# A change to a kernel

A Trainium2 kernel in Tile. Each change is traced through the code before it is run; then its result is given, and at the end why.

## The inputs

From the reference program:

~~~python
kernel_name = 'mk_gnn_ffn_d1_gnn_r16_04af3c'
~~~

The reference program's inputs, by name, type and shape:

~~~text
x: float32 [3125, 256]
src: int32 [100000]
dst: int32 [100000]
edge_type_4: int32 [100000]
L0_gnn_weights: float32 [4, 4, 256, 256]
L0_gnn_roots: float32 [4, 256, 256]
L0_gnn_biases: float32 [4, 256]
L0_gnn_ln_gamma: float32 [4, 256]
L0_gnn_ln_beta: float32 [4, 256]
L0_ffn_gamma: float32 [256]
L0_ffn_beta: float32 [256]
L0_ffn_Wr: float32 [256, 8]
L0_ffn_br: float32 [8]
L0_ffn_W1: float32 [8, 256, 512]
L0_ffn_b1: float32 [8, 512]
L0_ffn_W2: float32 [8, 512, 256]
L0_ffn_b2: float32 [8, 256]
~~~

## The kernel

This version passes the check below. Parts that the changes do not touch are left out, as marked.

~~~python
import math
from contextlib import ExitStack, contextmanager
import concourse.bass as bass
import concourse.tile as tile
from concourse import mybir
from concourse.bass import ds
from concourse.masks import make_identity
from concourse._compat import with_exitstack
F32 = mybir.dt.float32
F16 = mybir.dt.float16
I32 = mybir.dt.int32
U32 = mybir.dt.uint32
U8 = mybir.dt.uint8
AF = mybir.ActivationFunctionType
ALU = mybir.AluOpType
AX = mybir.AxisListType
PSUM = bass.MemoryType.PSUM
DRAM = bass.MemoryType.DRAM
P = 128
N, D, E, R, DEPTH = 3125, 256, 100000, 4, 4
NT = (N + P - 1) // P
NROW = NT * P
PAD = NROW - N
NSLOT = (E + P - 1) // P
NEXP, HID = 8, 512
EPS = 1e-5
WIN = 24
SCALE = 64.0
WS, XS, HS = 512.0, 16.0, 4.0
WCOL = 4 * HID + 8 * D
WC0 = NT * 2 * D // NEXP
CH = 4096
# ... lines 33 to 40 stand in the diff
NKEY = R * NT
def expected_dst(k):
    u = min(1.0, k / E)
    return PAD + N * u * u, 2 * N * u * math.sqrt(max(u * (1 - u), 0.0) / E)
# ... lines 45 to 51 stand in the diff
HSB = 4
SOURCES = [*range(NDT, NT - 4), *reversed(range(NDT)), *range(NT - 4, NT)]
LATE = 3
FILL_BY, DENSE_BY, SPARE = 0.78, (1.0, .95, .95, .95), (0, 0.12, 0.12, 0)
GR = 16
NS = P // GR
ABUFS = 4
OB, OBUFS = HSB // 2, 3
YC, YB, LAG, WB = 5, 3, 2, 4
PB, PF, PD, PA, PW, PL = 0, 20, 20, 0, 20, 20
AHEAD = 6
def plan_blocks():
    best = {PAD: (0.0, None)}
    for v in range(PAD, ND):
        u = [E * math.sqrt(min(1.0, (k - PAD) / N)) for k in range(v, v + BWMAX + 1)]
        cum = [k - u[0] for k in u]
        most, least = ([k + d * 5 * math.sqrt(k) for k in cum] for d in (1, -1))
        first = int(u[0] - 5 * math.sqrt(u[0] * (1 - u[0] / E))) // P
        for w in range(1, min(BWMAX, P - v % P) + 1):
            m = max(0, min(-(-(int(most[w]) + GR) // P), T0 + 1 - max(first, 0)))
            runs = []
            for i in range(m):
                a, b = 0, w
                while i and a < w - 1 and most[a + 1] + GR <= P * i:
                    a += 1
                while i and b > a + 1 and least[b - 1] >= P * (i + 1):
                    b -= 1
                runs.append((a, b))
            c = best[v][0] + sum(RUN_COST + 0.07 * (b - a) for a, b in runs) + 0.2
            if v + w not in best or c < best[v + w][0]:
                best[v + w] = c, (v, w, runs)
    blocks, v = [], ND
    while v > PAD:
        blocks.append(best[v][1])
        v = blocks[-1][0]
    return blocks[::-1]
RUN_COST = 0.25
BLOCKS = plan_blocks()
NB = len(BLOCKS)
NQ = sum(len(m) for _, _, m in BLOCKS)
NQG = (NQ + P - 1) // P
NGR = T0 * P // GR
NBG = (NB + P - 1) // P
FILL = [(b, i) for b in reversed(range(NB)) for i in range(len(BLOCKS[b][2]))]
RUNS = [BLOCKS[b][2][i] for b, i in FILL]
def plan_windows():
# ... lines 98 to 108 stand in the diff
@with_exitstack
def body(ctx, tc, x, src, dst, etype, gw, groot, gbias, ggam, gbet,
         fgam, fbet, wr, br, w1, b1, w2, b2, tile_lo, block_v, pair_b, pair_v, pair_i, out):
    nc = tc.nc
    dram = ctx.enter_context(tc.tile_pool(name="dram", bufs=1, space=DRAM))
    xds = [dram.tile([NROW, D], F32, name=f"xd{i}") for i in range(DEPTH + 1)]
    tabs = [dram.tile([NROW, 2 * D], F16, name=f"tab{i}") for i in range(DEPTH)]
    const = ctx.enter_context(tc.tile_pool(name="const", bufs=1))
    ident = const.tile([P, P], F32, name="ident")
    make_identity(nc, ident)
    ident_h = const.tile([P, P], F16, name="ident_h")
    nc.vector.tensor_copy(ident_h, ident)
    nc.scalar.preload_act_table_set("natural_log_exp_and_others")
    iota_s = const.tile([P, P, HSB], F16, name="iota_s")
    nc.gpsimd.iota(iota_s, pattern=[[1, P], [0, HSB]], base=0, channel_multiplier=0, allow_small_or_imprecise_dtypes=True)
    ones_h = const.tile([P, P], F16, name="ones_h")
    nc.vector.memset(ones_h, 1.0)
    one_f = const.tile([P, P], F32, name="one_f")
    nc.vector.memset(one_f, 1.0)
    inv = const.tile([P, NT, R], F32, name="inv")
    okc = const.tile([P, 6], F32, name="okc")
    rvec = const.tile([P, 2, D], F32, name="rvec")
    wrs = const.tile([P, 2, NEXP], F32, name="wrs")
    b1s = const.tile([P, NEXP, 4], F32, name="b1s")
    brs = const.tile([P, NEXP], F32, name="brs")
    tv = const.tile([P, NT, 8], F32, name="tv")
    ti = const.tile([P, NT, 8], U32, name="ti")
    xtab = dram.tile([NROW, 2 * D], F16, name="xtab")
    badi = const.tile([1, 1], I32, name="badi")
# ... lines 138 to 142 left out
    otab = dram.tile([P, (NPAIR + OB - 1) // OB, R * WIN, HSB], F16, name="otab")
# ... lines 144 to 159 left out
    def load_x(t, j):
        if j == 0:
            nc.gpsimd.memset(t, 0.0)
        a = PAD if j == 0 else 0
        nc.sync.dma_start(t[a:], x[j * P + a - PAD:(j + 1) * P - PAD, :])
    def layernorm(pool, z, src_ap, tag, gam, bet, twice=False):
# ... lines 166 to 176 left out
        nc.scalar.activation(y, a, AF.Exp, scale=-0.5)
# ... lines 178 to 180 left out
        if gam is None:
            nc.vector.tensor_scalar(z, src_ap, mv[:, 0:1], b, op0=ALU.subtract, op1=ALU.mult)
            return
        nc.vector.scalar_tensor_tensor(z, src_ap, mv[:, 0:1], gam, op0=ALU.subtract, op1=ALU.mult)
        nc.vector.scalar_tensor_tensor(z, z, b, bet, op0=ALU.mult, op1=ALU.add)
    def load_split(pool, stage, l, into):
# ... lines 187 to 189 left out
        for i, a in enumerate((gbias, ggam, gbet)):
            nc.sync.dma_start(vec[:, i, :], row_bcast(a[l], D))
        yield
        for i in range(2):
# ... lines 194 to 196 left out
            yield
        for r in (R, *range(R)):
            for h in range(2):
                t = stage.tile([P, D], F32, tag="ex", name="wst")
                nc.sync.dma_start(t, (gw[l, r] if r < R else groot[l])[h * P:(h + 1) * P, :])
                nc.scalar.activation(wt[:, 0, r, h], t, AF.Copy, scale=WG)
                nc.vector.scalar_tensor_tensor(wt[:, 1, r, h], t, WG, wt[:, 0, r, h], op0=ALU.mult, op1=ALU.subtract)
                k = (l * (R + 1) + r) * 2 + h
                nc.scalar.activation(t, t, AF.Square, accum_out=wgq[:, k:k + 1])
                yield
    def put_x(y, j, l, to):
        hl = to[:, j]
        order["a"] = nc.scalar.activation(hl[:, :D], y, AF.Copy, scale=SCALE)
        nc.vector.scalar_tensor_tensor(hl[:, D:], y, SCALE, hl[:, :D], op0=ALU.mult, op1=ALU.subtract)
        nc.sync.dma_start(tabs[l][j * P:(j + 1) * P], hl)
    def load_layer(pool, l):
# ... lines 213 to 217 left out
        for i, a in enumerate((gbias, ggam, gbet)):
            nc.scalar.dma_start(vec[:, i, :], row_bcast(a[l], D))
        return wt, vec
    def route_tile(pool, ps, tag, x1, j):
        xn = pool.tile([P, D], F32, tag="rx", name="xn", bufs=2)
        layernorm(pool, xn, x1, "e", rvec[:, 0], rvec[:, 1], True)
        for _ in range(3):
            yield
        hl = pool.tile([P, 2 * D], F16, tag="rh", name="hlx", bufs=2)
        nc.scalar.activation(hl[:, :D], xn, AF.Copy, scale=XS)
        nc.vector.scalar_tensor_tensor(hl[:, D:], xn, XS, hl[:, :D], op0=ALU.mult, op1=ALU.subtract)
        nc.sync.dma_start(xtab[j * P:(j + 1) * P], hl)
        pt = ps.tile([P, 2, P], F32, tag=tag, name="ptx")
# ... lines 231 to 233 left out
        nc.scalar.activation(xT[:], pt[:], AF.Copy)
        for _ in range(2):
            yield
# ... lines 237 to 243 left out
        yield
    def in_order(key, ins):
        if key in order:
            tc.add_manual_dep(ins.ins, order[key].ins.name,
                              mybir.DependencyInfo(mybir.DependencyClass.NoSync, mybir.DependencyReason.DATA),
                              reason="tiles in order")
    def finish_tile(pool, ps, l, j, agg, wt, vec, isc, between=None, routes=None,
                    xhl=None, to=None, tags=("pt", 1, "po", 2)):
# ... lines 252 to 259 left out
        yield
        pt = ps.tile([P, 4, P], F32, tag=tags[0], name="pt", bufs=tags[1])
        pr = pt[:, 2:4, :].rearrange("p a b -> p (a b)")
        if xhl is None:
# ... lines 264 to 266 left out
            nc.scalar.activation(xT[:], pt[:, 0:2], AF.Copy)
        else:
            ph = pt[:, 0:2, :].rearrange("p a b -> p (a b)").bitcast(F16).rearrange("p (a b) -> p a b", b=P)
            for h in range(4):
                i = nc.tensor.transpose(ph[:, h], xhl[:, j, h * P:(h + 1) * P], ident_h)
# ... lines 272 to 274 left out
            nc.scalar.activation(xT, ph.rearrange("p (a b) n -> p a b n", a=2), AF.Copy)
            got = [agg(r) for r in range(2)]
        po = [ps.tile([P, 2, D], F32, tag=tags[2], name="po", bufs=tags[3]) for _ in range(2)]
        def product(o, lhs, r):
            for h in range(2):
                for k, (a, b) in enumerate(((0, 0), (0, 1), (1, 0))):
# ... lines 281 to 285 left out
        if xhl is None:
# ... lines 287 to 292 left out
        else:
            product(pr, lambda h, a: xT[:, a, h], R)
            for r in range(R):
                product(po[r // 2][:, r % 2], got[r], r)
                if r + 2 < R:
                    got.append(agg(r + 2))
                if between and r < R - 1:
                    between()
            nc.vector.scalar_tensor_tensor(acc, pr, 1.0 / (SCALE * WG), vec[:, 0], op0=ALU.mult, op1=ALU.add)
# ... lines 302 to 304 left out
        yield
        z = pool.tile([P, D], F32, tag="z", name="z")
        layernorm(pool, z, acc, "g", vec[:, 1], vec[:, 2])
        yield
        ex = pool.tile([P, D], F32, tag="ex", name="ex")
        nc.scalar.activation(ex, z, AF.Relu, scale=-1.0)
        nc.scalar.activation(ex, ex, AF.Exp, scale=-1.0)
        yield
# ... lines 313 to 315 left out
        yield
# ... lines 317 to 322 left out
        yield
        if l == DEPTH - 1:
            if routes:
                routes[1].append(route_tile(routes[0], ps, "pg", y, j))
            else:
                yield from route_tile(pool, ps, "pt", y, j)
    def count_rows(ps, j, row):
        pc = ps.tile([P, R], F32, tag="pt", name="pc", bufs=1)
        for r in range(R):
            nc.tensor.matmul(pc[:, r:r + 1], row(r), one_f[0:1, 0:1], start=True, stop=True)
        nc.vector.tensor_scalar(inv[:, j, :], pc[:, :], 1.0, None, op0=ALU.max)
        nc.vector.reciprocal(inv[:, j, :], inv[:, j, :])
    fast = ctx.enter_context(ExitStack())
    gat = fast.enter_context(tc.tile_pool(name="gat", bufs=1))
    parts = [(gat if i else const).tile([P, NT, 2 * D], F16, name=f"xhl{i}") for i in range(2)]
    xhl = parts[0]
    wall0 = parts[0].rearrange("p a d -> p (a d)").rearrange("p (e c) -> p e c", e=NEXP)
    code = const.tile([P, NPAIR, 2], F16, name="code")
    gsrc = const.tile([P, NSLOT - T0], I32, name="gsrc")
    offs = const.tile([1, (NPAIR + 2) // 3, 4], U8, name="offs")
    nc.vector.memset(offs, 0.0)
    iota_b = {}
    for w in range(1, BWMAX + 1):
        iota_b[w] = gat.tile([P, NKEY, w], F16, name=f"iota_b{w}")
        nc.gpsimd.iota(iota_b[w], pattern=[[1, NKEY], [NKEY, w]], base=0, channel_multiplier=0,
# ... lines 348 to 350 left out
    with tc.tile_pool(name="prep", bufs=1) as prep, tc.tile_pool(name="pps", bufs=2, space=PSUM) as pps:
        raws = []
        G = NSLOT // P
        for name, a, pad in (("d", dst, 0), ("s", src, 0), ("r", etype, 200)):
# ... lines 355 to 363 left out
            raws.append(raw)
# ... lines 365 to 375 left out
        for c, d in cuts:
            if c == 0:
                nc.sync.dma_start(xall[PAD:, 0], x[0:P - PAD])
            a = max(c, 1)
            nc.sync.dma_start(xall[:, a:d], x[a * P - PAD:d * P - PAD].rearrange("(j p) d -> p j d", p=P))
# ... lines 381 to 386 left out
        def columns(raw, col, add):
# ... lines 388 to 390 left out
            else:
                nc.scalar.activation(rf, raw, AF.Copy)
            rfs.append(rf)
            for g in range(0, 7, 4):
# ... lines 395 to 400 left out
                nc.scalar.activation(col[:, g * P:(g + w) * P], pt[:, :w, :].rearrange("p a b -> p (a b)"), AF.Copy)
        columns(raws[0], cd, PAD)
# ... lines 403 to 407 left out
        for i in range(NS):
            pb = pps.tile([P, 512], F32, tag="pb", name="pb", bufs=4)
            nc.tensor.matmul(pb[:, :T0], sel[:, i], cdh[:, :T0], start=True, stop=True)
            for g in range(NBG):
                junk = prep.tile([P, T0], F16, tag="junk", name="junk", bufs=2)
                k, h = divmod(i, 2)
                if h:
                    nc.scalar.activation(junk, pb[:, :T0], AF.Sign, bias=bh[:, g:g + 1], scale=-1.0,
# ... lines 416 to 419 left out
        columns(raws[1], cs_i, PAD)
# ... lines 421 to 437 left out
        for g in range(NBG):
            eq = prep.tile([P, NQG * P], F16, tag="eq", name="eq", bufs=NBG)
            nc.vector.tensor_scalar(eq, pbr, bid[:, g:g + 1], None, op0=ALU.is_equal)
            eqs.append(eq)
# ... lines 442 to 456 left out
        for c, d in cuts:
# ... lines 458 to 463 left out
            nc.scalar.activation(y, a, AF.Exp, scale=-0.5)
# ... lines 465 to 469 left out
            for j in range(c, d):
                if j % 5 in (1, 3):
                    nc.vector.tensor_scalar(xall[:, j], xall[:, j], mv[:, j, 0:1], b[:, j - c:j - c + 1],
                                            op0=ALU.subtract, op1=ALU.mult)
                else:
                    nc.scalar.activation(xall[:, j], xall[:, j], AF.Identity, bias=a[:, j - c:j - c + 1],
                                         scale=b[:, j - c:j - c + 1])
            nc.scalar.activation(xhl[:, c:d, :D], xall[:, c:d], AF.Copy, scale=SCALE)
            nc.vector.scalar_tensor_tensor(xhl[:, c:d, D:], xall[:, c:d], SCALE, xhl[:, c:d, :D],
                                           op0=ALU.mult, op1=ALU.subtract)
            stored = nc.sync.dma_start(tabs[0][c * P:d * P].rearrange("(j p) d -> p j d", p=P), xhl[:, c:d])
# ... lines 481 to 483 left out
        cds = cd[:, T0:NSLOT].rearrange("p (q two) -> p q two", two=2)
        pb = pps.tile([P, 512], F32, tag="pb", name="pb", bufs=4)
        nc.tensor.matmul(pb[:, :NPAIR], sel0, cds[:, :, 0], start=True, stop=True)
        lo = prep.tile([P, NPAIR], F32, name="lo")
        nc.scalar.dma_start(lo, row_bcast(tile_lo, NPAIR))
        off = prep.tile([P, NPAIR], F32, name="off")
        nc.vector.tensor_sub(off, pb[:, :NPAIR], lo)
        nc.vector.tensor_scalar(off, off, 0.0, float(SEGW - WIN), op0=ALU.max, op1=ALU.min)
        for i in range(3):
            nc.vector.tensor_copy(offs[:, :(NPAIR + 2 - i) // 3, i], off[0:1, i::3])
        nc.vector.tensor_add(off, off, lo)
        rel = prep.tile([P, NPAIR, 2], F32, name="rel")
        nc.vector.tensor_sub(rel, cds, off[:, :, None].to_broadcast([P, NPAIR, 2]))
        nc.vector.scalar_tensor_tensor(code, cr[:, T0:NSLOT].rearrange("p (q two) -> p q two", two=2), float(WIN), rel,
                                       op0=ALU.mult, op1=ALU.add)
        last = E - (NSLOT - 1) * P
        ok = prep.tile([P, NPAIR, 2], F32, name="ok")
        nc.vector.tensor_scalar(ok, rel, 0.0, None, op0=ALU.is_ge)
        nc.vector.scalar_tensor_tensor(ok, rel, float(WIN), ok, op0=ALU.is_lt, op1=ALU.mult)
        nok = prep.tile([P, 2], F32, name="nok")
        nc.vector.memset(nok, 0.0)
        okf = ok.rearrange("p q two -> p (q two)")
        nc.vector.tensor_reduce(nok[:, 0:1], okf[:, :2 * NPAIR - 1], axis=AX.X, op=ALU.add)
        nc.vector.tensor_copy(nok[:last, 1:2], okf[:last, 2 * NPAIR - 1:])
        nc.vector.tensor_reduce(okc[:, 0:1], nok, axis=AX.X, op=ALU.add)
        with tc.issue_after(stored.ins):
            nc.sync.dma_start(csr, cs_i)
            nc.sync.dma_start(cdr[0], cd)
            nc.sync.dma_start(cdr[1], cr)
# ... lines 513 to 523 stand in the diff
        weights = {}
# ... lines 525 to 530 stand in the diff
            def one_hots(q):
                nonlocal qc, qh, hs
                a, b = RUNS[q]
                w = b - a
                if q % P == 0:
                    g = q // P
                    qr = aux.tile([P, P], F32, tag="qr", name="qr", bufs=2)
                    nc.gpsimd.indirect_dma_start(out=qr, out_offset=None, in_=ctab,
                                                 in_offset=bass.IndirectOffsetOnAxis(ap=ki[:, g:g + 1], axis=0))
                    nc.vector.tensor_scalar(qr, qr, pv[:, 0, g:g + 1], None, op0=ALU.subtract)
                    pt = fps.tile([P, P], F32, tag="pt", name="pt", bufs=1)
                    nc.tensor.transpose(pt, qr, ident)
                    qi = aux.tile([P, 2, P], I32, tag="qi", name="qi", bufs=1)
                    nc.vector.tensor_copy(qi[:, 0], pt)
                    nc.vector.tensor_scalar(qi[:, 1], qi[:, 0], 7, None, op0=ALU.arith_shift_right)
                    nc.vector.tensor_scalar(qi[:, 0], qi[:, 0], P - 1, None, op0=ALU.bitwise_and)
                    qh = aux.tile([P, P], F16, tag="qh", name="qh", bufs=1)
                    nc.scalar.activation(qh, qi[:, 0], AF.Copy)
                    qc = aux.tile([P, P], F32, tag="qc", name="qc", bufs=1)
                    nc.vector.tensor_scalar(qc, qi[:, 1], 30000.0, -30000.0, op0=ALU.min, op1=ALU.max)
                if q % HSB == 0:
                    hs = aux.tile([P, P, HSB], F16, tag="o", name="hs", bufs=2 + -(-AHEAD // HSB))
                    nc.vector.tensor_tensor(hs, iota_s, qh[:, None, q % P:q % P + HSB].to_broadcast([P, P, HSB]),
                                            op=ALU.is_equal)
                hk = aux.tile([P, NKEY, w], F16, tag="hk", name="hk", bufs=AHEAD + 2)
                nc.vector.tensor_scalar(hk, iota_b[w], qc[:, q % P:q % P + 1], None, op0=ALU.is_equal)
                ahead[q] = hs[:, :, q % HSB], hk
            q = 0
# ... lines 559 to 566 stand in the diff
                cols = cnts[j][:, :, k:k + w]
                if m == 0:
                    nc.scalar.activation(cols, iota_b[w], AF.Copy, scale=0.0, saturate=False)
                    continue
                pa = fps.tile([P, NKEY, w], F32, tag="pd", name="pa", bufs=3)
                for i, (a, b) in enumerate(runs):
                    while made is None or made < min(q + AHEAD, NQ - 1):
                        made = 0 if made is None else made + 1
                        one_hots(made)
                    nc.tensor.matmul(pa[:, :, a:b], *ahead.pop(q), start=i == 0, stop=i == m - 1)
                    q += 1
                    if i < m - 1:
                        yield 1
# ... lines 580 to 606 stand in the diff
                return given[r][:, :, s, c0:] if given else cnts[j][:, r * NT + s, c0:]
            given = None if j in cnts else early.pop(j, None) or load_group(adjp, j, w)
            looks = []
            for k in range(w):
# ... lines 611 to 617 stand in the diff
                        c = part * D + h * P
                        nc.tensor.matmul(pd[:, r - r0, h], xhl[:, s, c:c + P], counts(r, s),
# ... lines 620 to 629 stand in the diff
                yield "begun"
            for r0 in range(0, R, step):
                pd = begun.get(r0) or fps.tile([P, step, 2, n], F32, tag="pd", name="pd", bufs=3)
                for r in range(r0, r0 + step):
                    for h in range(2):
                        yield from products(pd, r, r0, h, SOURCES[-LATE:] if r0 in begun and h == 0 else SOURCES)
# ... lines 636 to 647 stand in the diff
            if c < 2:
                a, t3 = w1[e, c * P:(c + 1) * P, :], t.rearrange("p (k c) -> p k c", k=1)
                nc.sync.dma_start(t, a)
            else:
                a, t3 = w2[e, (c - 2) * 2 * P:(c - 1) * 2 * P, :], t.rearrange("p (k c) -> p k c", k=2)
                nc.sync.dma_start(t3, a.rearrange("(k p) o -> p k o", p=P))
            o = aux.tile([P, 1024], F16, tag="bgo", name="bgo")
            o4 = o.rearrange("p (k s c) -> p k s c", s=2, k=1 if c < 2 else 2)
            nc.scalar.activation(o4[:, :, 0], t3, AF.Copy, scale=WS)
            nc.vector.scalar_tensor_tensor(o4[:, :, 1], t3, WS, o4[:, :, 0], op0=ALU.mult, op1=ALU.subtract)
            nc.sync.dma_start(wtab[:, e, c * 1024:(c + 1) * 1024], o)
            nc.scalar.activation(t, t, AF.Square, accum_out=wsq[:, c // 2, 2 * e + c % 2:2 * e + c % 2 + 1])
        def weight_load(aux, e):
            nc.sync.dma_start(wall0[:, e], wtab[:, e, :WC0])
        spare = [(weight_chunk, i) for i in range(4 * NEXP)]
# ... lines 663 to 671 stand in the diff
                for _ in w.pop(0):
                    pass
        @contextmanager
        def sooner(n):
# ... lines 676 to 682 stand in the diff
            more = load_split(wl, fw, l + 1, weights) if 0 < l < DEPTH - 1 else iter(())
            xhl, nxt = parts[l % 2], parts[1 - l % 2]
            work = []
# ... lines 686 to 692 stand in the diff
                    oo = held["o"] = gbp.tile([P, R * WIN, HSB], F16, tag="oo", name="oo", bufs=OBUFS)
                    if l:
                        nc.sync.dma_start(oo, otab[:, q // OB])
                    else:
                        w = min(HSB, 2 * (NPAIR - q))
                        if w < HSB:
                            nc.vector.memset(oo, 0.0)
                        nc.vector.tensor_tensor(
                            oo[:, :, :w], iota_s[:, :R * WIN, :w],
                            code[:, q:q + w // 2].rearrange("p q two -> p (q two)")[:, None, :].to_broadcast([P, R * WIN, w]),
                            op=ALU.is_equal)
                        nc.sync.dma_start(otab[:, q // OB], oo)
                oo = held["o"]
                for i in range(2):
                    g = gbp.tile([P, 2 * D], F16, tag="g", name="g")
                    nc.gpsimd.indirect_dma_start(
                        out=g, out_offset=None, in_=tabs[l],
                        in_offset=bass.IndirectOffsetOnAxis(ap=gsrc[:, 2 * q + i:2 * q + i + 1], axis=0))
                    g2.append(g)
                    o2.append(oo[:, :, 2 * (q % OB) + i])
                held[q] = g2, o2
            def stage_b(q, seg):
                g2, o2 = held.pop(q)
                m = 3 if l == 0 else 2
                pg = fps.tile([P, m, R * WIN], F32, tag="pg", name="pg", bufs=2)
                for h in range(2):
                    for i in range(2):
                        for part in range(2):
                            nc.tensor.matmul(pg[:, h], g2[i][:, part * D + h * P:part * D + (h + 1) * P], o2[i],
                                             start=i + part == 0, stop=i + part == 2)
                if l == 0:
                    for i in range(2):
                        nc.tensor.matmul(pg[:, 2], ones_h, o2[i], start=i == 0, stop=i == 1)
                if q % 3 == 0:
                    with ExitStack() as behind:
                        if len(adds) >= 4:
                            behind.enter_context(tc.issue_after(adds[-4].ins))
                        held["v"] = nc.vector.value_load(offs[0:1, q // 3].bitcast(I32), min_val=0, max_val=2**24 - 1)
                v = held["v"]
                v = (v % 256, v // 256 % 256, v // 65536)[q % 3]
                v = nc.s_assert_within(v, min_val=0, max_val=SEGW - WIN,
                                       skip_runtime_bounds_check_because="places are cut to this range")
                d = seg[:, :, :, ds(v, WIN)]
                adds.append(nc.vector.tensor_add(d, d, pg.rearrange("p h (r w) -> p h r w", r=R)))
            def finish(j, agg):
                tags = {"tags": ("pg", 2, "pd", 3)} if j == NT - 1 else {}
# ... lines 739 to 751 stand in the diff
                        yield 1
                    ag = keep[0]
                    for k in reversed(range(w)):
                        part = ag[..., k * P:(k + 1) * P]
                        for i, _ in enumerate(finish(j + k, lambda r, o=part: lambda h, a: o[:, a, r, h])):
                            yield 6 if i == 1 else 0
            def next_counts(j, cseg):
                c = cntb if j < NDT else inv[:, j, :]
                for r in range(R):
                    nc.sync.dma_start(c[:, r:r + 1], cseg[0:1, r, :P])
                if j >= NDT:
                    nc.vector.tensor_scalar(c, c, 1.0, SCALE, op0=ALU.max, op1=ALU.mult)
# ... lines 764 to 774 stand in the diff
                        return lambda h, a: sh[:, a, h]
                    for i, _ in enumerate(finish(j, parts)):
                        yield 6 if i == 1 else 0
            def advance(gen, due):
                while due >= 1:
                    c = next(gen, "end")
                    if c == "begun":
                        continue
                    if c is None or c == "end":
                        return min(due, 24.0)
                    due -= c
                return due
            loads = list(range(NEXP))
            dense = dense_all()
            if l:
                cnts.clear()
# ... lines 791 to 797 stand in the diff
            def more_fill():
                for _ in range(2):
                    fdue[0] -= next(fill, 0)
            def step_routes(n):
                for g in routes:
                    if next(g, "end") == "end":
                        routes.remove(g)
            if l:
                while next(dense) != "begun":
                    pass
            for q in range(NPAIR + LOOK):
                if q < NPAIR:
                    with sooner(PA):
                        stage_a(q)
                b = q - LOOK
                if b < 0:
                    continue
                while cur < TILE_OF[b]:
                    cur += 1
                    old = seg
                    drain(work)
                    if old is not None:
                        if l == 0:
                            next_counts(cur - 1, old[:, 2])
                        work.append(from_seg(cur - 1, old))
                    seg = segp.tile([P, 2 if l else 3, R, SEGW], F32, tag="seg", name="seg")
                    if old is None:
                        nc.gpsimd.memset(seg[..., :SEGW], 0.0)
                    else:
                        if l:
                            nc.vector.tensor_copy(seg[..., :OVER], old[..., P:SEGW])
                        else:
                            nc.scalar.activation(seg[..., :OVER], old[..., P:SEGW], AF.Copy)
                        nc.scalar.memzero(seg[..., OVER:SEGW])
                with sooner(PB):
                    stage_b(b, seg)
                step_routes(2)
                for _ in range(2):
                    if work:
                        with sooner(PW if cur < NT - 1 else PL):
                            c = next(work[0], None)
                        if c is None:
                            work.pop(0)
                        else:
                            due -= c
                if q >= NPAIR // 2 and q % 4 == 0:
                    next(more, None)
                    if l == DEPTH - 1 and loads:
                        weight_load(aux, loads.pop(0))
                with sooner(PF):
                    fdue[0] = advance(fill, fdue[0] + frate)
                with sooner(PD):
                    due = advance(dense, due + rate)
                bdue += SPARE[l]
                while bdue >= 1 and spare:
                    fn, i = spare.pop(0)
                    with tc.issue_after(order["a"].ins):
                        fn(aux, i)
                    bdue -= 1
# ... lines 857 to 863 stand in the diff
            while l == DEPTH - 1 and loads:
                weight_load(aux, loads.pop(0))
            if l == 0:
                next_counts(cur, seg[:, 2])
            work.append(from_seg(cur, seg))
            with sooner(PL):
# ... lines 870 to 883 stand in the diff
        nc.vector.tensor_reduce(okc[:, 2:3], cntd, axis=AX.XY, op=ALU.add)
        nc.vector.tensor_reduce(bd[:, 0:2], vmax, axis=AX.X, op=ALU.add)
        nc.vector.scalar_tensor_tensor(bd[:, 2:3], bd[:, 0:1], 16.0, bd[:, 1:2], op0=ALU.mult, op1=ALU.add)
        nc.vector.tensor_scalar(bd[:, 2:3], bd[:, 2:3], 17.0 + DEPTH, None, op0=ALU.add)
        nc.vector.tensor_scalar(okc[:, 1:2], bd[:, 2:3], BOUND, None, op0=ALU.is_lt)
        nc.vector.tensor_reduce(bd[:, 3:4], inv, axis=AX.XY, op=ALU.min)
        nc.vector.tensor_scalar(okc[:, 3:4], bd[:, 3:4], 65000.0 * SCALE / AG, bd[:, 2:3], op0=ALU.mult, op1=ALU.is_gt)
        nc.vector.tensor_reduce(mxs, wgq, axis=AX.X, op=ALU.add)
        nc.vector.tensor_scalar(okc[:, 4:5], mxs, (64000.0 / WG) ** 2, None, op0=ALU.is_lt)
        pc = fps.tile([1, 6], F32, tag="pt", name="pcb", bufs=1)
        nc.tensor.matmul(pc, one_f[:, 0:1], okc, start=True, stop=True)
        for i, v in enumerate((E - T0 * P, P, T0 * P, P, P, P)):
            nc.vector.memset(want[:, i:i + 1], float(v))
        nc.vector.tensor_tensor(want, pc, want, op=ALU.not_equal)
    fast.close()
    few = ctx.enter_context(tc.tile_pool(name="few", bufs=1))
    wall = few.tile([P, NEXP, WCOL - WC0], F16, name="wall")
    b2s = few.tile([P, NEXP, D], F32, name="b2s")
    for e in range(NEXP):
        nc.gpsimd.dma_start(wall[:, e], wtab[:, e, WC0:])
    nc.gpsimd.dma_start(b2s, bass.AP(tensor=b2.tensor, offset=b2.offset, ap=[[0, P], [D, NEXP], [1, D]]))
    NSL = (2 * N + NEXP * (P - 1)) // P
    with tc.tile_pool(name="rt", bufs=1) as rt, tc.tile_pool(name="fe", bufs=2) as fe, \
            tc.tile_pool(name="feps", bufs=2, space=PSUM) as ps:
        y2 = dram.tile([2 * CH + NSL * P, D], F32, name="y2")
        i_e = rt.tile([P, NEXP, NT], F16, name="i_e")
        nc.gpsimd.iota(i_e, pattern=[[1, NEXP], [0, NT]], base=0, channel_multiplier=0, allow_small_or_imprecise_dtypes=True)
        tri = rt.tile([P, P], F16, name="tri")
        nc.gpsimd.memset(tri, 1.0)
        nc.gpsimd.affine_select(out=tri, in_=tri, compare_op=ALU.is_gt, fill=0.0, base=0, pattern=[[1, P]], channel_multiplier=-1)
# ... lines 914 to 928 left out
        nc.vector.memset(ti[:PAD, 0], NEXP)
# ... lines 930 to 934 left out
        pp = ps.tile([P, 2, NEXP, NT], F32, tag="pt", name="pp")
        m2 = mk[:, 2].rearrange("p e t -> p (e t)")
        nc.tensor.matmul(pp[:, 1].rearrange("p e t -> p (e t)"), ones_h, m2, start=True, stop=True)
# ... lines 938 to 965 left out
        placed = nc.vector.memset(pf[:PAD, :, 0:NT + 1:NT], -1.0)
# ... lines 967 to 971 left out
        pvx = ps.tile([P, NSL], F32, tag="py", name="pvx")
        for g0 in range(0, NK, 4):
# ... lines 974 to 984 left out
            nc.scalar.activation(ov[:, 1, :w], ov[:, 2, :w], AF.Copy, scale=dlo)
# ... lines 986 to 1008 left out
        def front(s):
# ... lines 1010 to 1012 left out
            px = ps.tile([P, 2, 2, P], F16, tag="pt", name="px")
# ... lines 1014 to 1017 left out
            nc.scalar.activation(xT, px, AF.Copy)
# ... lines 1019 to 1030 left out
        def hidden(xT, e, bs, w1v, w2v):
            ph = ps.tile([P, 4, P], F32, tag="ph", name="ph", bufs=3)
            hf = fe.tile([P, 4, P], F32, tag="hf", name="hf", bufs=3)
            for k in range(4):
                for h in range(2):
                    for i, (a, b) in enumerate(((0, 0), (0, 1), (1, 0))):
                        nc.tensor.matmul(ph[:, k], w1v[:, h, a, k * P:(k + 1) * P], xT[:, b, h],
                                         start=h + i == 0, stop=h + i == 3)
            for k in range(4):
                nc.scalar.activation(hf[:, k], ph[:, k], AF.Gelu, bias=bs[:, k:k + 1], scale=1.0 / (WS * XS))
            hh = fe.tile([P, 2, 4, P], F16, tag="hh", name="hh", bufs=LAG + 2)
            nc.scalar.activation(hh[:, 0], hf, AF.Copy, scale=HS)
            nc.vector.scalar_tensor_tensor(hh[:, 1], hf, HS, hh[:, 0], op0=ALU.mult, op1=ALU.subtract)
            return e, w2v, hh
        def output(s, e, w2v, hh):
            py = ps.tile([P, D], F32, tag="py", name="py")
            for k in range(4):
                for i, (a, b) in enumerate(((0, 0), (0, 1), (1, 0))):
# ... lines 1049 to 1056 left out
            scat.append(st)
# ... lines 1058 to 1060 left out
        for s in range(NSL + LAG):
            if s < NSL:
# ... lines 1063 to 1065 left out
                ahead.append((s,) + hidden(xTs.pop(s), *of))
            if s >= LAG:
                output(*ahead.pop(0))
        fence = nc.vector.memset(rt.tile([1, 1], F32, name="fence"), 0.0)
        def behind(ins, first):
            tc.add_manual_dep(ins.ins, first.ins.name,
# ... lines 1072 to 1075 left out
        for c in range(0, NT, YC):
# ... lines 1077 to 1081 left out
            for k in range(2):
                y2k = y2[k * CH:k * CH + NROW]
                q = (nc.sync, nc.scalar)[k]
                if c == 0:
                    behind(q.dma_start(yt[PAD:, k, 0], y2k[PAD:P]), fence)
# ... lines 1087 to 1092 left out
            if c == 0:
                nc.sync.dma_start(out[0:P - PAD], xall[PAD:, 0])
            nc.sync.dma_start(out[a * P - PAD:(c + w) * P - PAD].rearrange("(j p) d -> p j d", p=P), xall[:, a:c + w])
# ... lines 1096 to 1100 left out
        pq = ps.tile([1, 3], F32, tag="pt", name="pq")
# ... lines 1102 to 1124 left out
def general(tc, x, xds, csr, cdr, inv, one_f, load_x, layernorm, load_layer, finish_tile, count_rows):
    nc = tc.nc
    with tc.tile_pool(name="sl", bufs=1) as sl, tc.tile_pool(name="sw", bufs=2) as sw, \
            tc.tile_pool(name="sps", bufs=1, space=PSUM) as ps:
        iota_f = sl.tile([P, R * P], F32, name="iota_f")
        nc.gpsimd.iota(iota_f, pattern=[[1, R * P]], base=0, channel_multiplier=0, allow_small_or_imprecise_dtypes=True)
        cs_i = sl.tile([P, csr.shape[1]], I32, name="cs_i")
        cd = sl.tile([P, csr.shape[1]], F32, name="cd")
        cr = sl.tile([P, csr.shape[1]], F32, name="cr")
# ... lines 1134 to 1180 left out
def general_experts(tc, x1d, rvec, tv, ti, ident, w1, b1, w2, b2, layernorm, out):
    nc = tc.nc
    with tc.tile_pool(name="gew", bufs=1) as gw, tc.tile_pool(name="ge", bufs=2) as ge, \
            tc.tile_pool(name="geps", bufs=2, space=PSUM) as ps:
# ... lines 1185 to 1188 left out
        for e in range(NEXP):
# ... lines 1190 to 1195 left out
            for j in range(NT):
# ... lines 1197 to 1200 left out
                pt = ps.tile([P, 2, P], F32, tag="pt", name="pt")
# ... lines 1202 to 1225 left out
                py = ps.tile([P, D], F32, tag="py", name="py")
# ... lines 1227 to 1231 left out
                a = PAD if j == 0 else 0
                rows = out[j * P + a - PAD:(j + 1) * P - PAD, :]
# ... lines 1234 to 1244 left out
def build(shapes):
    import concourse.bacc as _bacc
    nc = _bacc.Bacc("TRN2", target_bir_lowering=False, num_devices=1)
    args = [nc.dram_tensor(n, shapes[n][0], shapes[n][1], kind="ExternalInput").ap() for n in _INS + ["tile_lo", "block_v", "pair_b", "pair_v", "pair_i"]]
    args.append(nc.dram_tensor("out", (N, D), F32, kind="ExternalOutput").ap())
# ... lines 1250 to 1252 left out
def arrays_of(inputs):
# ... lines 1254 to 1257 left out
    first = np.full((NBG * P,), float(NROW), np.float32)
    first[:NB] = [b[0] for b in BLOCKS]
    a["block_v"] = np.ascontiguousarray(first.reshape(NBG, P).T)
    top = np.full((NQG * P,), -1.0, np.float32)
    i = np.full((NQG * P,), float(NGR), np.float32)
    for q, (b, k) in enumerate(FILL):
        v[q], i[q], top[q] = b, k * (P // GR) + NS // 2 * T0 / 2, float((BLOCKS[b][0] + BLOCKS[b][2][k][0]) * NKEY * P)
    a["pair_b"] = v
    a["pair_i"] = np.ascontiguousarray(i.reshape(NQG, P).T)
    a["pair_v"] = np.ascontiguousarray(top.reshape(NQG, P).T)
    return {n: np.ascontiguousarray(t, dtype=t.dtype) for n, t in a.items()}
def kernel(**inputs):
    from concourse.bass_utils import run_bass_kernel_spmd
    a = arrays_of(inputs)
    nc = build({n: (v.shape, mybir.dt.from_np(v.dtype)) for n, v in a.items()})
    return run_bass_kernel_spmd(nc, [a], core_ids=[0]).results[0]["out"]
~~~

## The check

Each version is built for the chip and then run in the instruction-level simulator with its race detector on. The run must end, and the outputs must be finite and agree with the reference within bounds. A version can fail by a data race, a semaphore race, a deadlock, NaN or inf, wrong values, a read of memory that it has not written, or a refusal by the build. The simulator fills memory that was never written with NaN and refuses most reads of bytes that still belong to an earlier tile. Tile gives a tile its slot at its first write; tiles of one tag take their slots in the order in which the code first writes them, while other ready work may be reordered; a deadlock over slots is found when the kernel is built. The race detector takes semaphore waits and drains, with what follows from them, as order. Queue order serves between TensorE's matmuls and transposes, except in the row-tile case below; on another engine it does not order a compute instruction's write after an earlier compute instruction's read, whatever the distance. It also counts as data races, when nothing orders them, two engines on one PSUM bank and 32-partition quadrant, reads included; two matmuls from different row tiles of one tiling mode into one bank and quadrant; and two Pool instructions in which different Q7 cores both read or both write the same 16 partitions, the cores being counted from each operand's start partition. A wait on an engine's compute instruction covers its earlier compute instructions. Most reads of SBUF or PSUM bytes last written under another tensor's name are refused, padding included.

## Change 1, to the kernel above

~~~diff
--- before.py
+++ after.py
@@ -33,8 +33,9 @@
 assert NROW <= CH
 BOUND = 60000.0 / SCALE
 F8 = mybir.dt.float8e4
-NDT = 9
-ND = NDT * P
+NDT = 10
+KC = 64
+ND = (NDT - 1) * P + KC
 BWMAX = 5
 WG, AG = 128.0, 0.5
 FS = 1 / 8
@@ -45,7 +46,7 @@
 def dense_slots():
     for t in range(NSLOT, 0, -2):
         m, s = expected_dst(P * t)
-        if m + 5 * s + 2 <= ND:
+        if m + 5 * s <= ND:
             return t
 T0 = dense_slots()
 NPAIR = (NSLOT - T0) // 2
@@ -98,11 +99,11 @@
     tiles, hi = [], []
     for q in range(NPAIR):
         m, s = expected_dst(P * (T0 + 2 * q))
-        lo = max(0.0, math.floor(m - 5.5 * s - 1))
+        lo = max(0.0, math.floor(m - 5 * s - 1))
         tiles.append(min(NT - 1, int(lo) // P))
-        hi.append(math.ceil(m + 5.5 * s + 1))
+        hi.append(math.ceil(m + 5 * s + 1))
     width = max(h - P * t for h, t in zip(hi, tiles)) + WIN + 1
-    assert width <= 2 * P
+    assert width <= 2 * P and tiles[0] == NDT - 1
     return tiles, (width + 15) // 16 * 16
 TILE_OF, SEGW = plan_windows()
 OVER = SEGW - P
@@ -513,11 +514,11 @@
     big = fast.enter_context(tc.tile_pool(name="big", bufs=1))
     adjd = dram.tile([NDT, P, R, NT * P], F8, name="adjd")
     cntd = big.tile([P, NDT, R], F32, name="cntd")
-    both = big.tile([P, 2, R, P], F32, name="both")
+    both = big.tile([P, R, 2, P], F32, name="both")
+    nc.vector.memset(cntd, 0.0)
     cntb = big.tile([P, R], F32, name="cntb")
     mxs = big.tile([P, 1], F32, name="mxs")
-    with tc.tile_pool(name="gb", bufs=11) as gbp, tc.tile_pool(name="seg", bufs=2) as segp, \
-            tc.tile_pool(name="fw", bufs=2) as fw, \
+    with tc.tile_pool(name="gb", bufs=11) as gbp, tc.tile_pool(name="fw", bufs=2) as fw, \
             tc.tile_pool(name="fps", bufs=2, space=PSUM) as fps:
         LOOK = 3
         adds = []
@@ -525,6 +526,8 @@
         early = {}
         filled = [False] * NDT
         cnts = {}
+        def width(j):
+            return KC if j == NDT - 1 else P
         def fill_blocks(aux):
             ahead = {}
             made = qc = qh = hs = None
@@ -559,8 +562,9 @@
             for start, w, runs in reversed(BLOCKS):
                 m = len(runs)
                 j, k = divmod(start, P)
-                if k + w == P:
-                    cnts[j] = aux.tile([P, NKEY, P], F8, tag="cnts", name="cnts", bufs=3)
+                if k + w == width(j):
+                    cnts[j] = aux.tile([P, NKEY * P], F8, tag="cnts", name="cnts", bufs=3)
+                    cnts[j] = cnts[j][:, :NKEY * width(j)].rearrange("p (k d) -> p k d", k=NKEY)
                     if j == 0:
                         nc.scalar.activation(cnts[0][:, :, :PAD], iota_b[1].to_broadcast([P, NKEY, PAD]), AF.Copy,
                                              scale=0.0, saturate=False)
@@ -580,27 +584,29 @@
                 nc.scalar.activation(cols, pa, AF.Copy, scale=FS, saturate=False)
                 if k == (0 if j else PAD):
                     filled[j] = True
-                    nc.sync.dma_start(adjd[j].rearrange("p r e -> p (r e)"), cnts[j].rearrange("p k d -> p (k d)"))
+                    nc.sync.dma_start(adjd[j].rearrange("p r e -> p (r e)")[:, :NKEY * width(j)],
+                                      cnts[j].rearrange("p k d -> p (k d)"))
                 yield 1
         def count_dense(j):
+            n = width(j)
             pc = fps.tile([P, R], F32, tag="pt", name="pc", bufs=1)
             for r in range(R):
                 for s in range(NT):
-                    nc.tensor.matmul(pc[:, r:r + 1], cnts[j][:, r * NT + s], ones_h[:, 0:1],
+                    nc.tensor.matmul(pc[:n, r:r + 1], cnts[j][:, r * NT + s], ones_h[:, 0:1],
                                      start=s == 0, stop=s == NT - 1)
-            nc.vector.tensor_scalar(cntd[:, j, :], pc, 1.0 / FS, None, op0=ALU.mult)
+            nc.vector.tensor_scalar(cntd[:n, j, :], pc[:n], 1.0 / FS, None, op0=ALU.mult)
             if j == NDT - 1:
                 nc.vector.tensor_add(inv[:, j, :], cntd[:, j, :], cntb)
             else:
                 nc.vector.tensor_copy(inv[:, j, :], cntd[:, j, :])
             nc.vector.tensor_scalar(inv[:, j, :], inv[:, j, :], 1.0, SCALE, op0=ALU.max, op1=ALU.mult)
             nc.vector.reciprocal(inv[:, j, :], inv[:, j, :])
-        def dense_tiles(aux, adjp, l, xhl, j, w, keep, known):
+        def dense_tiles(aux, adjp, l, xhl, j, w, keep, known, first):
             ag = aux.tile([P, 2, R, 2, w * P], F16, tag="ag", name="ags")
             keep.append(ag)
-            step = 2 // w
             c0 = PAD // 2 * 2 if j == 0 and w == 1 else 0
-            n = w * P - c0
+            n = (w - 1) * P + width(j + w - 1) - c0
+            step = R if R * 2 * n <= 512 else 2 // w
             if c0:
                 nc.scalar.memzero(ag[..., :c0])
             def counts(r, s):
@@ -611,7 +617,8 @@
                 if given and (j + k) % (DEPTH - 1) == l - 1:
                     for r in range(R):
                         g = given[r][:, k].rearrange("p s d -> p (s d)").bitcast(I32)
-                        looks += [g[:, :NT * P // 8], g[:, NT * P // 8:]]
+                        m = NT * width(j + k) // 4
+                        looks += [g[:, c:min(c + NT * P // 8, m)] for c in range(0, m, NT * P // 8)]
             def products(pd, r, r0, h, these):
                 for i, s in enumerate(these):
                     for part in range(2):
@@ -620,10 +627,12 @@
                                          start=s == SOURCES[0] and part == 0, stop=s == SOURCES[-1] and part == 1)
                     if i % 5 == 4 or i == len(these) - 1:
                         if looks:
-                            nc.vector.tensor_tensor(bits, bits, looks.pop(0), op=ALU.bitwise_or)
+                            g = looks.pop(0)
+                            b = bits[:, :g.shape[-1]]
+                            nc.vector.tensor_tensor(b, b, g, op=ALU.bitwise_or)
                         yield n / P * (i % 5 + 1) / 5
             begun = {}
-            if w == 2 and j + w == NDT:
+            if first:
                 for r in range(3):
                     begun[r] = fps.tile([P, step, 2, n], F32, tag="pd", name="pd", bufs=3)
                     yield from products(begun[r], r, r, 0, SOURCES[:-LATE])
@@ -636,12 +645,13 @@
                 if j + w == NDT:
                     while not known:
                         yield None
-                    for r in range(r0, r0 + step):
-                        part = pd[:, r - r0, :, (w - 1) * P:]
-                        nc.vector.tensor_add(part, part, both[:, :, r])
-                hi, lo = (ag[:, a, r0:r0 + step, :, c0:] for a in range(2))
-                nc.scalar.activation(hi, pd, AF.Copy, scale=AG / (SCALE * FS))
-                nc.vector.scalar_tensor_tensor(lo, pd, AG / (SCALE * FS), hi, op0=ALU.mult, op1=ALU.subtract)
+                    nc.vector.tensor_add(pd, pd, both[:, r0:r0 + step, :, :n])
+                for k, (c, d) in enumerate(((c0, c0 + n), (c0 + n, w * P))):
+                    if c < d:
+                        t = both[:, r0:r0 + step, :, c:d] if k else pd
+                        hi, lo = (ag[:, a, r0:r0 + step, :, c:d] for a in range(2))
+                        nc.scalar.activation(hi, t, AF.Copy, scale=AG / (SCALE * FS))
+                        nc.vector.scalar_tensor_tensor(lo, t, AG / (SCALE * FS), hi, op0=ALU.mult, op1=ALU.subtract)
         def weight_chunk(aux, i):
             e, c = divmod(i, 4)
             t = aux.tile([P, 512], F32, tag="bgt", name="bgt")
@@ -663,9 +673,11 @@
         def load_group(pool, j, w):
             given = {}
             for r in range(R):
-                given[r] = pool.tile([P, 2, NT, P], F8, tag="adj", name="adj", bufs=ABUFS)[:, :w]
+                n = NT * width(j + w - 1)
+                t = pool.tile([P, 2 * NT * P], F8, tag="adj", name="adj", bufs=ABUFS)
+                given[r] = t[:, :w * n].rearrange("p (j s d) -> p j s d", j=w, s=NT)
                 nc.sync.dma_start(given[r].rearrange("p j s d -> p j (s d)"),
-                                  adjd[j:j + w, :, r].rearrange("j p e -> p j e"))
+                                  adjd[j:j + w].rearrange("j p r e -> p j (r e)")[:, :, r * n:(r + 1) * n])
             return given
         def drain(w):
             while w:
@@ -676,7 +688,7 @@
             tc.cur_priority -= n
             yield
             tc.cur_priority += n
-        def layer(l, aux, wl, adjp):
+        def layer(l, aux, wl, adjp, segp):
             if l not in weights:
                 drain([load_split(wl, fw, l, weights)])
             wt, vec = weights[l]
@@ -686,7 +698,10 @@
             routes = []
             boundary = []
             held = {}
-            wide = 2 if l else 1
+            groups = [(j, 1) for j in reversed(range(NDT))]
+            if l:
+                groups = [(j, 2) for j in range(NDT - 3, 0, -2)] + [(0, 1)]
+                groups.insert(2, (NDT - 1, 1))
             def stage_a(q):
                 g2, o2 = [], []
                 if q % OB == 0:
@@ -739,13 +754,11 @@
                 return finish_tile(fw, fps, l, j, agg, wt, vec, inv, more_fill if l == 0 else None,
                                    (aux, routes) if l == DEPTH - 1 else None, xhl, nxt, **tags)
             def dense_all():
-                for top in range(NDT, 0, -wide):
-                    w = min(wide, top)
-                    j = top - w
+                for j, w in groups:
                     while l == 0 and not filled[j]:
                         yield None
                     keep = []
-                    for c in dense_tiles(aux, adjp, l, xhl, j, w, keep, boundary):
+                    for c in dense_tiles(aux, adjp, l, xhl, j, w, keep, boundary, l and (j, w) == groups[0]):
                         yield c
                     if l == 0:
                         count_dense(j)
@@ -764,11 +777,11 @@
                     nc.vector.reciprocal(c, c)
             def from_seg(j, t):
                 if j < NDT:
-                    nc.scalar.activation(both, t[:, :2, :, :P], AF.Copy, scale=FS)
+                    nc.scalar.activation(both.rearrange("p r h n -> p h r n"), t[:, :2, :, :P], AF.Copy, scale=FS)
                     boundary.append(j)
                 else:
                     def parts(r):
-                        sh = aux.tile([P, 2, 2, P], F16, tag="sh", name="sh", bufs=2)
+                        sh = aux.tile([P, 2, 2, P], F16, tag="sh", name="sh", bufs=4 if l else 2)
                         nc.scalar.activation(sh[:, 0], t[:, :2, r, :P], AF.Copy, scale=AG / SCALE)
                         nc.vector.scalar_tensor_tensor(sh[:, 1], t[:, :2, r, :P], AG / SCALE, sh[:, 0],
                                                        op0=ALU.mult, op1=ALU.subtract)
@@ -791,7 +804,7 @@
             fill = fill_blocks(aux) if l == 0 else iter(())
             seg = None
             cur = TILE_OF[0] - 1
-            rate = ((NDT - (PAD / P if wide == 1 or NDT % 2 else 0)) * R * 2 * 5 + NDT * (l == 0) - (30 - 6 * LATE / 5 if l else 0) + 6 * NT) / (NPAIR * DENSE_BY[l])
+            rate = ((ND - PAD) / P * R * 2 * 5 + NDT * (l == 0) - (30 - 6 * LATE / 5 if l else 0) + 6 * NT) / (NPAIR * DENSE_BY[l])
             frate = NQ / (NPAIR * FILL_BY)
             due = bdue = 0.0
             fdue = [0.0]
@@ -857,7 +870,7 @@
             drain([fill])
             drain([dense, more])
             if 0 < l < DEPTH - 1:
-                early[NDT - 2] = load_group(adjp, NDT - 2, 2)
+                early[groups[0][0]] = load_group(adjp, *groups[0])
             while l == DEPTH - 1 and spare:
                 fn, i = spare.pop(0)
                 fn(aux, i)
@@ -870,14 +883,16 @@
                 drain(work)
             while routes:
                 step_routes(len(routes))
-        with tc.tile_pool(name="wl0", bufs=1) as wl, tc.tile_pool(name="aux", bufs=1) as aux:
-            layer(0, aux, wl, None)
-        with tc.tile_pool(name="wl", bufs=2) as wl, tc.tile_pool(name="adj", bufs=1) as adjp:
+        with tc.tile_pool(name="seg0", bufs=2) as segp, tc.tile_pool(name="wl0", bufs=1) as wl, \
+                tc.tile_pool(name="aux", bufs=1) as aux:
+            layer(0, aux, wl, None, segp)
+        with tc.tile_pool(name="seg", bufs=2) as segp, tc.tile_pool(name="wl", bufs=2) as wl, \
+                tc.tile_pool(name="adj", bufs=1) as adjp:
             bits = adjp.tile([P, NT * P // 8], I32, name="bits")
             nc.vector.memset(bits, 0)
             for l in range(1, DEPTH):
                 with tc.tile_pool(name="aux", bufs=1) as aux:
-                    layer(l, aux, wl, adjp)
+                    layer(l, aux, wl, adjp, segp)
             nc.vector.tensor_scalar(bits, bits, 0x40404040, None, op0=ALU.bitwise_and)
             nc.vector.tensor_reduce(mxs, bits, axis=AX.X, op=ALU.max)
             nc.vector.tensor_scalar(okc[:, 5:6], mxs, 0.0, None, op0=ALU.is_equal)
~~~

### Trace

1. The hunks, in order.
- Constants: NDT 9→10, KC=64, ND=1216.
- `dense_slots` and `plan_windows`: margins reduced, an assert on `tiles[0]`.
- Setup: `both` becomes [P,R,2,P]; `cntd` gets a memset; the seg pool leaves the shared `with`.
- `width(j)`: 64 for tile 9, 128 for the others.
- `fill_blocks`: flat `cnts` tile with a view, partial store to `adjd`.
- `count_dense`: 64 output partitions for tile 9.
- `dense_tiles`: new `n`, `step`, `first`, `looks` chunks, add of `both`, a second copy loop.
- `load_group`: flat `adj` tile.
- `layer`: takes `segp`, uses a list `groups`, new `rate`, `sh` bufs 4 after layer 0, new early key.
- Pools: seg0 for layer 0, seg for the later layers.

2. Constants. PAD=75, NT=25, NKEY=100. At t=466: u=0.59648, m=1186.8, s=5.78, m+5s=1215.8, which is ≤1216. So T0=466 (below the 512 columns of `pb`) and NPAIR=158. `tiles[0]`: lo=floor(1186.8-28.9-1)=1156, and 1156//128=9=NDT-1, so the assert holds. SEGW: s peaks near 6.4, so width is about 127+67+25=219, below 256. Keys: 1215*12800=15.55M, below 2^24, so they stay exact in F32.

3. Blocks with ND off a tile boundary. At v=1215, `w` may run to 5, so `best` gains entries above 1216. The walk back starts at `v = ND` and takes only entries ending there. Because `P - v % P` bounds w, a block ends at 1152 and at each lower multiple of 128. Thus `k + w == width(j)` is met once for tile 9 (at 64) and once for each lower tile (at 128), before any write of its columns.

4. Layout of `adjd`. The store for j=9 writes columns 0..6399 of each row of `adjd[9]`, in order (r, s, d) with d=64. The load takes `r * n:(r + 1) * n` with n=25*64=1600, the same order, ending at 6400. Is an unwritten byte read? No: 4*1600=6400. For pairs of full tiles n=3200 and the whole row was written. Groups for l>0 are (7,2),(5,2),(9,1),(3,2),(1,2),(0,1); every tile appears once, and tile 9 is never in a pair, so mixed widths cannot arise.

5. PSUM shapes. n=64: 4*2*64=512 fp32, step 4, one bank. n=54 for tile 0: 432, step 4. n=128: step 2, 512. n=256: step 1, 512. Each (r,h) accumulates from `SOURCES[0]` to `SOURCES[-1]` before the next starts in that bank. With `first`, three banks each hold h=0 open, and that h is finished before h=1. No clearing of another open sum occurs; the Trainium skill's PSUM page makes the start flag clear the bits of a whole bank and the written quadrants, which here meets only finished data. SOURCES has 11+10+4=25 entries.

6. The boundary tile. `from_seg(9)` writes all of `both` through the permuted view, 3 free dims, scaled by FS. `tensor_add(pd, pd, both[:, 0:4, :, :64])` has shapes [P,4,2,64] throughout, with one PSUM input. The copy loop runs (0,64) from pd and (64,128) from `both`, so all 128 columns of `ag` are written. For tile 0, c0+n=128, so the second trip is empty and `memzero` covers 0..73. Both scales agree. `known` is filled by `boundary.append(j)`, emitted after the write of `both`, and Tile tracks its read and next-layer overwrite.

7. Counts. `pc[:64]` is written for tile 9 and only `pc[:n]` is read. Rows 64..127 of `cntd[:, 9]` come from the new memset, so the add with `cntb` is defined. `next_counts(9)` is called before `from_seg(9)` is appended, so `cntb` is written before `count_dense(9)`, which follows the wait on `known`.

8. `looks`. For tile 9, m=400 int32: one chunk, exactly the width of `bits`. Full tiles have m=800: two chunks of 400. At most 8 entries per tile are popped among some 40 chances per tile group. 1600-byte and 3200-byte offsets keep the int32 view aligned.

9. Does layer 0 lock on `cnts` (3 slots) or `pd` (3 slots)? Fill reaches tile 6 after about 160 of roughly 770 runs; at 770/123=6.3 per step that is step 25. Dense tile 9 holds one pd until boundary, known at b≈13 (lo≥1280 means slot 492). Its cnts are released near step 14, before 25. Later tiles: `cnts[3]` near step 56, and dense 6 has used about 181 units at 3.27, step 55. `cnts[1]` near 82 against dense 4 near 88. An inversion there is a question: fill copies would wait for a slot whose readers come later, and stuck `pa` tiles could take the pd slots.

10. The same estimate on the old numbers gives `cnts[1]` at about 84 against 88, so the method misjudges by a few steps or such a lag is tolerated; this compares two estimates and does not prove the new lag safe. The new lag is one or two steps worse, partly offset by tile 9 costing 20 units instead of 40. This remains open as a risk, not a finding.

11. In layers 1 to 3 the boundary group comes third, so the three `begun` banks no longer wait on `boundary`. The early load uses `groups[0]`=(7,2), and `early.pop(7)` finds it. `drain([dense, more])` comes after the pair loop, when tile 9 has long been appended, so `while not known` ends.

12. Space. In layers after 0 the seg pool shrinks by 2*4352 bytes (SEGW 240 before, 224 now) and `sh` adds 2048. `cnts`, `adj`, `ag` and `both` keep their sizes. NQ may cross 768, making NQG 7, which adds 256 bytes per `eq` buffer in prep. The total cannot be formed from the printed lines; growth is small.

13. Weighing. Indices, layouts and unwritten bytes all close. The riskiest new access is the short `adjd[9]` read, closed by `r * n:(r + 1) * n` matching the 6400 stored columns. What remains is the pacing of fill against dense in layer 0, which could show as a slot deadlock at build. The forecast is that the version passes.

Verdict before the run: it passes the check (chance of passing: 74 in 100).

### Result

The version deadlocked.

~~~text
DeadlockException: Deadlock detected!
Tile cnts_8374 (needed by I-8385, InstActivation from kernel.py::584) is waiting for a slot of tag 'cnts' (without tag= or offset=, a tile's tag is its name) of pool 'aux' (bufs=3); all of that tag's slots are held by cnts_4787, cnts_5748, cnts_6962.
Tile pa_8447 (needed by I-8450, InstMatmult from kernel.py::580) is waiting for a slot of tag 'pd' of pool 'fps' (bufs=3); all of that tag's slots are held by pa_8375, pa_8386, pa_8434.
Tile hk_8509 (needed by I-8510, InstTensorScalarPtr from kernel.py::559) is waiting for a slot of tag 'hk' (without tag= or offset=, a tile's tag is its name) of pool 'aux' (bufs=8); all of that tag's slots are held by hk_8389, hk_8392, hk_8395, hk_8435, hk_8440, hk_8443, hk_8448, hk_8451.
Tile hs_8603 (needed by I-8604, InstTensorTensor from kernel.py::556) is waiting for a slot of tag 'o' of pool 'aux' (bufs=4); all of that tag's slots are held by hs_8387, hs_8438, hs_8507, hs_8525.
Tile qc_8871 (needed by I-8872, InstTensorScalarPtr from kernel.py::553) is waiting for a slot of tag 'qc' (without tag= or offset=, a tile's tag is its name) of pool 'aux' (bufs=1); all of that tag's slots are held by qc_6883.
Tile qh_8869 (needed by I-8870, InstActivation from kernel.py::551) is waiting for a slot of tag 'qh' (without tag= or offset=, a tile's tag is its name) of pool 'aux' (bufs=1); all of that tag's slots are held by qh_6881.
Tile sh_9283 (needed by I-9284, InstActivation from kernel.py::785) is waiting for a slot of tag 'sh' (without tag= or offset=, a tile's tag is its name) of pool 'aux' (bufs=2); all of that tag's slots are held by sh_9262, sh_9265.
Tile seg_10022 (needed by I-10024, InstActivation from kernel.py::844) is waiting for a slot of tag 'seg' (without tag= or offset=, a tile's tag is its name) of pool 'seg0' (bufs=2); all of that tag's slots are held by seg_8226, seg_9231.
[cut]
~~~

## Trying a fix

Steps 9 and 10 left this open: `cnts_8374` finds three held slots, while `pa_8375`, `pa_8386` and `pa_8434` fill `pd` ahead of dense matmuls traced later. The repair must hold each fourth allocation until `count_dense(j + 3)` is traced; another `cnts` slot costs 12800 bytes. The message is cut.

~~~diff
--- before.py
+++ after.py
@@ -526,4 +526,5 @@
         early = {}
         filled = [False] * NDT
+        counted = set()
         cnts = {}
         def width(j):
@@ -564,4 +565,6 @@
                 j, k = divmod(start, P)
                 if k + w == width(j):
+                    while j + 3 < NDT and j + 3 not in counted:
+                        yield None
                     cnts[j] = aux.tile([P, NKEY * P], F8, tag="cnts", name="cnts", bufs=3)
                     cnts[j] = cnts[j][:, :NKEY * width(j)].rearrange("p (k d) -> p k d", k=NKEY)
@@ -763,4 +766,5 @@
                     if l == 0:
                         count_dense(j)
+                        counted.add(j)
                         yield 1
                     ag = keep[0]
@@ -811,5 +815,5 @@
             def more_fill():
                 for _ in range(2):
-                    fdue[0] -= next(fill, 0)
+                    fdue[0] -= next(fill, 0) or 0
             def step_routes(n):
                 for g in routes:
@@ -868,5 +872,6 @@
                         fn(aux, i)
                     bdue -= 1
-            drain([fill])
+            while next(fill, "end") != "end":
+                next(dense, None)
             drain([dense, more])
             if 0 < l < DEPTH - 1:
~~~

Every reader of the oldest `cnts` tile is now traced before the fourth tile and its `pa` tiles, so the slot cycle cannot form. `advance` accepts None, `more_fill` turns it into 0, and the final loop steps `dense` too, so a waiting fill still ends. No bytes are added. The remaining risk is a second fault behind the deadlock, such as space in the left-out pools or a race in the later layers; the version should more likely pass. Chance of passing: 77 in 100.

The patched version passed the check.

The run confirms that the added wait lets the build finish and the check pass; the patched version was not run on a chip. The patch cures the fault for the check. It gives up only fill's freedom to start a fourth `cnts` tile before the count of the tile three above it. No run tested `or 0` or the loop that steps `dense` at the end alone, so neither is proven needed. The word "must" before the patch is too strong: waiting for `count_dense(j + 3)` is enough, but no run shows that a somewhat earlier fourth allocation would always deadlock.

## Why change 1 failed

The rule comes from the code and the message: three `cnts` slots, and first writes of a tag taken in code order. The fourth tile waits for the last reads of the oldest one, in `products` and `count_dense`. If those reads are emitted later and still need a `pd` slot, `pa` tiles that wait to be copied into the fourth tile can hold all three, and neither side can go on. Emitting the reads first excludes this. Before the change only the pacing of fill against dense kept the cycle from forming.

On a chip. The build stops while the instructions are being ordered, so no program exists and nothing reaches a chip.

The trace in hindsight. Step 9 named the right mechanism and had the deciding numbers: "`cnts[1]` near 82 against dense 4 near 88". It left the inversion as a question. Its run counts are also likely high: by `plan_blocks` tiles 9, 8 and 7 take about 26, 52 and 52 runs, so fill reaches tile 6 after about 130 runs, not 160. It ignored that `advance(fill, ...)` stands before `advance(dense, ...)` in a step. It also ignored that `fdue[0] -= next(fill, 0)` lets fill run ahead of its credit, up to six runs per `finish`, about one step.

Step 10 then set the inversion beside an estimate of the old version whose working is not shown, and rightly left the risk open. There too only pacing kept three `cnts` slots enough; nothing in the printed fill loop waited for a count, as the patched version now does.

Step 13 listed the pacing as a risk and forecast a pass regardless.

To carry over. When a change shifts the pace of two generators that share a tag with few slots, check that code order itself puts the last reader of the oldest tile before the first write of the next one, or that a reader emitted later needs nothing that work stuck behind that write can hold. An estimate from average rates does not show that, least of all where one generator can be advanced on credit.
